# A change to a kernel

A Trainium2 kernel in Tile. Each change is traced through the code before it is run; then its result is given, and at the end why.

## The inputs

The reference program's inputs, by name, type and shape:

~~~text
x: float32 [8, 256, 256]
ctx_2048: float32 [8, 77, 512]
mask_BxS2_ik0: int32 [8, 77]
g_xattn: float32 [2]
g_ffn: float32 [2]
L0_xattn_b: float32 [1]
L0_ffn_gate_w: float32 [64, 256]
L0_ffn_gate_bias: float32 [64]
L0_ffn_Wg: float32 [64, 176, 256]
L0_ffn_Wu: float32 [64, 176, 256]
L0_ffn_Wd: float32 [64, 256, 176]
L0_ffn_Sg: float32 [352, 256]
L0_ffn_Su: float32 [352, 256]
L0_ffn_Sd: float32 [256, 352]
L1_xattn_w_qkv: float32 [768, 256]
L1_xattn_w_proj: float32 [256, 256]
L1_xattn_b_proj: float32 [256]
L1_ffn_norm_w: float32 [256]
L1_ffn_w1: float32 [1024, 256]
L1_ffn_w3: float32 [1024, 256]
L1_ffn_w2: float32 [256, 1024]
L1_ffn_gate_w: float32 [8, 256]
L1_ffn_a1: float32 [8, 16, 256]
L1_ffn_b1: float32 [8, 1024, 16]
L1_ffn_a3: float32 [8, 16, 256]
L1_ffn_b3: float32 [8, 1024, 16]
L1_ffn_a2: float32 [8, 16, 1024]
L1_ffn_b2: float32 [8, 256, 16]
~~~

## The kernel

This version passes the check below. Parts that the changes do not touch are left out, as marked.

~~~python
import numpy as np
from contextlib import ExitStack
import concourse.bass as bass
import concourse.tile as tile
from concourse import mybir
from concourse.masks import make_identity
from concourse._compat import with_exitstack
F32 = mybir.dt.float32
F32R = mybir.dt.float32r
BF = mybir.dt.bfloat16
F16 = mybir.dt.float16
I32 = mybir.dt.int32
# ... lines 13 to 15 left out
PSUM = bass.MemoryType.PSUM
P = 128
B, S, D = 8, 256, 256
T = B * S
NT = T // P
KC = 77
KP = 78
E, EI, TOPK = 64, 176, 8
# ... lines 24 to 34 stand in the diff
    return ap.to_broadcast(shape)
class K:
    pass
def consts(k):
# ... lines 39 to 48 left out
    k.iota = cp.tile([P, NSP + U], F16, name="iota")
    nc.gpsimd.iota(k.iota, pattern=[[1, NSP + U]], base=0, channel_multiplier=0,
                   allow_small_or_imprecise_dtypes=True)
    k.tokid = cp.tile([P, NT], F32, name="tokid")
    nc.gpsimd.iota(k.tokid, pattern=[[P, NT]], base=0, channel_multiplier=1,
# ... lines 54 to 59 left out
    nc.sync.dma_start(g[:, 0:2], k.gx.partition_broadcast(P))
    nc.sync.dma_start(g[:, 2:4], k.gf.partition_broadcast(P))
    k.tg = cp.tile([P, 4], F32, name="tg")
    nc.scalar.activation(k.tg, g, AF.Tanh)
    k.bb = cp.tile([P, 1], F32, name="bb")
    nc.sync.dma_start(k.bb, k.b0.partition_broadcast(P))
def lnstats(k, xt, pool, n=2):
    nc = k.nc
    st = pool.tile([P, n, 6], F32, name="lnst")
# ... lines 69 to 74 left out
    nc.vector.tensor_scalar(ve, mv[:, :, 1], 1e-5, None, ALU.add)
# ... lines 76 to 78 left out
def phase1(k, tc):
    nc = k.nc
    with ExitStack() as ctx:
        wp = ctx.enter_context(tc.tile_pool(name="p1w", bufs=1))
# ... lines 83 to 88 stand in the diff
        psT = ctx.enter_context(tc.tile_pool(name="psT", bufs=1, space=PSUM))
        mski = wp.tile([1, B, KC], I32, name="mski")
        mskb = wp.tile([1, B, 4, KC], BF, name="mskb")
# ... lines 92 to 99 left out
        def xload(a, b):
            nc.sync.dma_start(k.x1[:, 2 * a:2 * b, :], k.x[a * S:b * S, :].rearrange("(n p) d -> p n d", p=P))
# ... lines 102 to 104 left out
        nc.scalar.dma_start(vst, k.v)
        xload(1, 3)
        consts(k)
# ... lines 108 to 114 stand in the diff
                js = slice(32 * j, 32 * j + 32)
                nc.scalar.copy(kbd[b][js, :, j, :], kst[js, b])
            nc.gpsimd.memset(vaug[b][:, :, 32:33], 1.0)
            nc.gpsimd.tensor_copy(vaug[b][:, :, 0:32], vst[:, b].rearrange("q (h d) -> q h d", h=8))
        for j in range(2):
            nc.vector.tensor_scalar(mskb[:, :, j, :], mski, 1.0, 1e30, ALU.subtract, ALU.mult)
# ... lines 121 to 127 left out
        st = {}
        def rows(b, nm, scale):
            xt = k.x1[:, 2 * b:2 * b + 2, :]
            mv, rs = lnstats(k, xt, sp)
            if scale:
                nc.vector.tensor_scalar(rs, rs, scale, None, ALU.mult)
            h = bp.tile([P, 2, D], F32, name=nm)
            if not scale and b < HB:
                for j in range(2):
                    nc.gpsimd.tensor_scalar(h[:, j, :], xt[:, j, :], mv[:, j, 0:1], rs[:, j:j + 1], ALU.subtract, ALU.mult)
                return h
            nb = sp.tile([P, 2], F32, name="nb")
            nc.vector.scalar_tensor_tensor(nb, mv[:, :, 0], -1.0, rs, ALU.mult, ALU.mult)
            for j in range(2):
                nc.scalar.activation(h[:, j, :], xt[:, j, :], AF.Identity, bias=nb[:, j:j + 1], scale=rs[:, j:j + 1])
            return h
        def turn(h, dst):
            tp = psT.tile([P, 2, S], F32, name="tp")
            for c in range(2):
                for j in range(2):
                    nc.tensor.transpose(tp[:, c, j * P:(j + 1) * P], h[:, j, c * P:(c + 1) * P], k.identf)
            nc.scalar.copy(dst, tp)
# ... lines 150 to 156 left out
        def scores(u):
            b, j = u // 2, u % 2
            qT = st['qT', b]
            sps = psS.tile([P, 2, 512], F32, name="sps")
            for c in range(2):
                nc.tensor.matmul(sps[:, c, 0:308], k.onesb[0:1, :],
                                 mskb[0:1, b, :, :].rearrange("p a b -> p (a b)"), start=True, stop=False)
                nc.tensor.matmul(sps[:, c, 0:308], qT[:, c, j * P:(j + 1) * P],
                                 kbd[b][:, c].rearrange("p a q -> p (a q)"), start=False, stop=True)
            sv = sps[:, :, 0:308].rearrange("p c (h q) -> p c h q", h=4)
            nm = sp.tile([P, 2, 4], F32, name="nm")
            nc.vector.tensor_reduce(nm, sv, AX.X, ALU.max, negate=True)
            nc.vector.tensor_scalar(nm, nm, k.bb, k.bb, ALU.subtract, ALU.add)
# ... lines 170 to 173 left out
        def turn_p(u):
            ee = st.pop(('ee', u))
            st['p', u] = []
            for g in range(2):
                pt = psP.tile([KC, 4, P], F32, name=f"pt{g}")
                for hh in range(4):
                    nc.tensor.transpose(pt[:, hh, :], ee[:, 4 * g + hh, :], k.identf)
                pts = bp.tile([KC, 4, P], F32, name=f"pts{g}")
                (nc.vector.tensor_copy if g and u < PU else nc.scalar.copy)(pts, pt)
# ... lines 183 to 199 left out
        def r2(b):
            lg = psT.tile([P, 2, E], F32, name="tp")
# ... lines 202 to 206 left out
            nc.scalar.activation(sl, lg, AF.Exp, scale=-1.0)
            nc.vector.tensor_scalar(sl, sl, 1.0, None, ALU.add)
            nc.vector.reciprocal(sl, sl)
        def s0(q):
            scr = scq[:, q % 2]
            sf = bp.tile([P, 4, E], F32, name="sf", bufs=1)
            nc.vector.tensor_tensor(sf, scr, gbias.unsqueeze(1).to_broadcast([P, 4, E]), ALU.add)
# ... lines 214 to 230 left out
            nc.vector.tensor_tensor(gsx[:, :, 0:8], M1.rearrange("p (t g) o -> p t (g o)", t=4),
                                    m1.rearrange("p (t g) o -> p t (g o)", t=4), ALU.add)
            st['sf'] = sf
        def s1(q):
# ... lines 235 to 243 left out
            nc.vector.tensor_tensor(mk.rearrange("p t (g a) -> p (t g) a", a=8),
                                    sf.rearrange("p t (g a) -> p (t g) a", a=8),
                                    gm.rearrange("p t g -> p (t g)").unsqueeze(2).to_broadcast([P, 32, 8]), ALU.mult)
            nc.vector.tensor_scalar(mk, mk, 0.0, None, ALU.add)
            st['mk'] = mk
        def s2(q):
# ... lines 250 to 258 left out
            rk = psT.tile([P, 4, E], F32, name="tp")
            for j in range(4):
# ... lines 261 to 263 left out
                nc.vector.tensor_tensor(cum[:, t + 1, :], cum[:, t, :], selb[:, t, :], ALU.add)
            nc.scalar.copy(k.rank[:, 4 * q:4 * q + 4, :], rk)
        def s3(q):
            ws = bp.tile([P, 4, E], F32, name="ws", bufs=1)
            nc.vector.tensor_tensor(ws, k.sel[:, 4 * q:4 * q + 4, :], scq[:, q % 2], ALU.mult)
            den = sp.tile([P, 4], F32, name="den")
            nc.vector.tensor_reduce(den, ws, AX.X, ALU.add)
            nc.vector.tensor_scalar(den, den, 1e-20, None, ALU.add)
            nc.vector.reciprocal(den, den)
            nc.vector.tensor_scalar(den, den, 2.5, k.tg[:, 2:3], ALU.mult, ALU.mult)
            w = bp.tile([P, 4, E], F32, name="w", bufs=1)
            nc.vector.tensor_tensor(w, ws, den.unsqueeze(2).to_broadcast([P, 4, E]), ALU.mult)
            nc.sync.dma_start(k.hd[q * 512:(q + 1) * 512, D:].rearrange("(n p) e -> p n e", p=P), w)
# ... lines 277 to 283 stand in the diff
            if n % 2 == 0 and b + 1 < B:
                q0(b + 1)
                operands(b + 1)
            if 1 <= n <= NT:
                turn_p(n - 1)
            if 2 <= n <= NT + 1:
# ... lines 290 to 292 left out
            for lag, f in ((4, r0), (5, r1), (6, r2)):
                if n >= lag and (n - lag) % 2 == 0 and (n - lag) // 2 < B:
                    f((n - lag) // 2)
# ... lines 296 to 334 stand in the diff
        sp = ctx.enter_context(tc.tile_pool(name="ds", bufs=1))
        op = ctx.enter_context(tc.tile_pool(name="do", bufs=3))
        tp = ctx.enter_context(tc.tile_pool(name="dt", bufs=1))
# ... lines 338 to 343 stand in the diff
        nbi = sp.tile([P, E], I32, name="nbi")
        nc.vector.tensor_scalar(nbi, cnt, 127.0, None, ALU.add)
# ... lines 346 to 350 left out
        nc.vector.tensor_tensor_scan(inc, k.ones64, nbf, 0.0, ALU.mult, ALU.add)
        bs = sp.tile([P, E], F32, name="bs")
        nc.vector.tensor_tensor(bs, inc, nbf, ALU.subtract)
        nc.vector.tensor_scalar(bs, bs, 128.0, 1.0 + U * P, ALU.mult, ALU.add)
        hf = sp.tile([P, NT, 8, 2], F16, name="hf")
        lf = sp.tile([P, NT, 8, 2], F16, name="lf")
        ip = ps.tile([P, NSP], F32, name="ip")
        io = k.iota.rearrange("p (c d) -> p c d", d=2)
        for q in range(4):
            qs = slice(4 * q, 4 * q + 4)
            pe = k.pe[:, qs]
            nc.vector.tensor_tensor(pe, k.rank[:, qs], bs.unsqueeze(1).to_broadcast([P, 4, E]), ALU.add)
            nc.vector.tensor_tensor(pe, pe, k.sel[:, qs], ALU.mult)
            for t in range(4 * q, 4 * q + 4):
                nc.vector.max(k.v8[:, t, :], k.pe[:, t, :])
            nc.vector.tensor_scalar(k.posi[:, qs], k.v8[:, qs], -1.0, None, ALU.add)
            hi = op.tile([P, 4, 8], I32, name="hi")
            lo = op.tile([P, 4, 8], I32, name="lo")
            nc.vector.tensor_single_scalar(hi, k.posi[:, qs], 7, ALU.arith_shift_right)
            nc.vector.tensor_single_scalar(lo, k.posi[:, qs], 127, ALU.bitwise_and)
            nc.vector.tensor_copy(hf[:, qs], hi.unsqueeze(3).to_broadcast([P, 4, 8, 2]))
            nc.vector.tensor_copy(lf[:, qs], lo.unsqueeze(3).to_broadcast([P, 4, 8, 2]))
            for t in range(4 * q, 4 * q + 4):
                a = op.tile([P, 8, NSP], F16, name="oa")
                nc.vector.tensor_tensor(a.rearrange("p j (c d) -> p j c d", d=2),
                                        io[:, U // 2:].unsqueeze(1).to_broadcast([P, 8, NSP // 2, 2]),
                                        hf[:, t].unsqueeze(2).to_broadcast([P, 8, NSP // 2, 2]), ALU.is_equal)
                o = op.tile([P, 8, P], F16, name="ob")
                nc.vector.tensor_tensor(o.rearrange("p j (c d) -> p j c d", d=2),
                                        io[:, 0:P // 2].unsqueeze(1).to_broadcast([P, 8, P // 2, 2]),
# ... lines 381 to 391 stand in the diff
        nc.vector.tensor_single_scalar(k.nit, tot[:, 1:2], 2, ALU.arith_shift_right)
        nc.vector.tensor_single_scalar(tot[:, 1:2], k.nit, 2, ALU.arith_shift_left)
        nc.vector.tensor_tensor(tot[:, 1:2], tot[:, 1:2], tot[:, 0:1], ALU.subtract)
        nc.vector.tensor_copy(k.nb, nbi[0:1, :])
        nc.vector.tensor_tensor(k.nb[:, E - 1:E], nbi[0:1, E - 1:E], tot[:, 1:2], ALU.add)
# ... lines 397 to 401 left out
def expert_parts(x, j):
# ... lines 403 to 405 left out
    return slice(0, P if j < 2 else EH), slice(a, a + n), slice(o + a, o + a + n)
def experts(k, tc):
    nc = k.nc
    with ExitStack() as ctx:
# ... lines 410 to 419 stand in the diff
        sg = s.tile([P, EI], F32, name="sg")
        hm = s.tile([P, EI], F32, name="hm")
# ... lines 422 to 424 left out
        tp = p.tile([P, 2, P], F32, name="tp")
        gu = [p.tile([P, 2 * EI], F32, name=f"gu{i}") for i in range(3)]
        hp = p.tile([EH, 2, P], F32, name="hp")
        yp = p.tile([P, D], F32, name="yp")
        z = s.tile([P, D], F32, name="z")
        nc.gpsimd.memset(z, 0.0)
# ... lines 431 to 437 stand in the diff
        sx = [tc.alloc_semaphore(f"e_x{i}") for i in range(U)]
        sy = [tc.alloc_semaphore(f"e_y{i}") for i in range(2)]
# ... lines 440 to 443 left out
        def counter(e, c):
            v = e.alloc_register("slot")
            e.reg_mov(v, c)
            return v, lambda: e.reg_add(v, v, 1)
        def nest(e, first, rest, end=None, second=None, only=None):
            n = {}
            def load(x):
                r = [e.alloc_register(f"n{x + i}") for i in range(8)]
                e.reg_load(r, k.nb[0:1, x:x + 8])
                for i in range(8):
                    n[x + i] = e.snap(r[i], donate=True, min_val=1, max_val=T // P + U - 1)
# ... lines 455 to 477 left out
        with tc.tile_critical(), nc.Block() as block:
            @block.sync
            def _(e):
                for x in range(RL, E):
                    if x >= RL + 2:
                        e.wait_ge(S["wv"], x - RL - 1)
                    for (o, i), q in zip(expert_load(k, x), (sgu, swd)):
                        e.dma_start(o, i).then_inc(q[x % RL], 16)
                n = e.value_load(k.nit[0:1, 0:1], min_val=1, max_val=NIT)
                with e.If(n < NIT):
                    c = e.alloc_register("zeroed")
                    e.reg_mov(c, 0)
                    with e.Fori(n, NIT, 1) as t:
                        e.reg_add(c, c, 16)
                        e.dma_start(k.yd[bass.ds(t * U * P + U * P, U * P), :].rearrange("(n p) d -> p n d", p=P),
                                    z.unsqueeze(1).to_broadcast([P, U, D])).then_inc(S["sz"], 16)
                    e.wait_ge(S["sz"], c)
                    e.sem_inc(S["js"], 1)
            @block.gpsimd
            def _(e):
# ... lines 498 to 504 stand in the diff
                    e.sem_inc(S["gx"], 1)
                def store(row, h, c):
# ... lines 507 to 513 stand in the diff
                e.tensor_copy(ix, k.idx[:, 0:U]).then_inc(S["ix"], 1)
                e.wait_ge(S["ix"], 1)
                for u in range(U):
# ... lines 517 to 519 left out
                with e.Fori(0, n, 1) as t:
                    c = e.snap(t * 16 + 16)
                    for u in range(U):
                        if u < U - 1:
                            ready(u + 1, c)
                        e.tensor_copy(ix[:, u:u + 1], k.idx[:, bass.ds(t * U + U + u, 1)]).then_inc(S["ix"], 1)
                        e.wait_ge(S["ix"], t * U + u + 2)
                        if u == 1:
                            stored(1, c)
                            store(t * U * P, 0, t * U + 5)
# ... lines 530 to 536 stand in the diff
                for u in range(1, U):
                    ready(u, n * 16 + 16)
                stored(1, n * 16 + 16)
                store(n * U * P, 0, n * U + 5)
                store(n * U * P + 2 * P, 1, n * U + 7)
# ... lines 542 to 544 left out
            def _(e):
                begin(e, "p")
                v, step = counter(e, 4)
                def rows():
                    for c in range(2):
                        i = e.transpose(tp[:, c, :], xs[:, c * P:(c + 1) * P], k.identf)
                    i.then_inc(S["pt"], 1)
                def hidden():
                    e.wait_ge(S["vm"], v)
                    for c in range(2):
                        i = e.transpose(hp[:, c, :], hm[:, c * EH:(c + 1) * EH], k.identf)
                    i.then_inc(S["ph"], 1)
                def down(x):
                    h = [wh[x % RH][0:EH, 4 * EI + c * D:4 * EI + (c + 1) * D] for c in range(2)]
                    l = [wl[x % RH][0:EH, 4 * EI + c * D:4 * EI + (c + 1) * D] for c in range(2)]
                    e.wait_ge(S["ah"], v)
                    for c in range(2):
                        e.matmul(yp, hh[:, c, :], h[c], start=(c == 0), stop=False)
                        e.matmul(yp, hh[:, c, :], l[c], start=False, stop=False)
                    e.wait_ge(S["vh"], v)
                    for c in range(2):
                        i = e.matmul(yp, hl[:, c, :], h[c], start=False, stop=(c == 1))
                    i.then_inc(S["pd"], 1)
                def slot(x, q):
                    h = [wh[x % RH][:, c * 2 * EI:(c + 1) * 2 * EI] for c in range(2)]
                    l = [wl[x % RH][:, c * 2 * EI:(c + 1) * 2 * EI] for c in range(2)]
                    e.wait_ge(S["ax"], v)
# ... lines 572 to 586 stand in the diff
                nest(e, slot, slot, down)
                hidden()
                e.wait_ge(S["ay"], v)
                step()
                down(E - 1)
            @block.scalar
            def _(e):
# ... lines 594 to 600 stand in the diff
                        return
                    if x >= RL and j % 2 == 0:
                        e.wait_ge((sgu if j == 0 else swd)[x % RL], 16 * (x // RL))
                    r, a, b = expert_parts(x, j)
                    e.activation(wh[x % RH][r, a], raw[r, b], AF.Copy).then_inc(S["wa"], 1)
                def split_rows(c):
                    e.wait_ge(S["pt"], c)
                    e.activation(xh, tp, AF.Copy).then_inc(S["ax"], 1)
# ... lines 609 to 614 stand in the diff
                    e.activation(ys[:, at], yp, AF.Copy).then_inc(S["ay"], 1)
# ... lines 616 to 660 stand in the diff
                    e.wait_ge(S["wa"], 4 * (x - 2) + j + 1)
                    r, a, b = expert_parts(x, j)
                    i = e.tensor_tensor(wl[x % RH][r, a], raw[r, b], wh[x % RH].bitcast(F32)[r, a], ALU.subtract)
                    if j == 3:
                        i.then_inc(S["wv"], 1)
                def split_rows(c):
                    e.wait_ge(S["ax"], c)
                    e.tensor_tensor(xl, tp, xh.bitcast(F32), ALU.subtract).then_inc(S["vx"], 1)
                def split_hidden():
                    e.wait_ge(S["ah"], v)
# ... lines 671 to 695 stand in the diff
def split(k, hi, lo, src, sc=1.0, eng='act'):
    nc = k.nc
    if eng == 'act':
        nc.scalar.activation(hi, src, AF.Copy, scale=sc)
    else:
        nc.vector.tensor_scalar(hi, src, sc, None, ALU.mult)
    if sc == 1.0:
        nc.vector.tensor_tensor(lo, src, hi.bitcast(F32), ALU.subtract)
    else:
        nc.vector.scalar_tensor_tensor(lo, src, sc, hi.bitcast(F32), ALU.mult, ALU.subtract)
# ... lines 706 to 710 left out
def attn1(k, tc):
    nc = k.nc
    with ExitStack() as ctx:
        zp = ctx.enter_context(tc.tile_pool(name="az", bufs=2))
        sp = ctx.enter_context(tc.tile_pool(name="as", bufs=4))
        rp = {i: ctx.enter_context(tc.tile_pool(name=f"a{i}", bufs=1)) for i in (1, 0, 2)}
        bp = ctx.enter_context(tc.tile_pool(name="ab", bufs=2))
        dp = ctx.enter_context(tc.tile_pool(name="ad", bufs=2, space=bass.MemoryType.DRAM))
        psM = ctx.enter_context(tc.tile_pool(name="aM", bufs=2, space=PSUM))
# ... lines 720 to 725 stand in the diff
        wqh = bp.tile([P, 2, 768], F32R, name="wqh", bufs=1)
        wql = bp.tile([P, 2, 768], F32R, name="wql", bufs=1)
        wph = zp.tile([P, 2, D], F32R, name="wph", bufs=1)
        wpl = zp.tile([P, 2, D], F32R, name="wpl", bufs=1)
# ... lines 730 to 739 left out
        gw1 = zp.tile([P, 2, 8], F32, name="gw1", bufs=1)
        nc.sync.dma_start(gw1, k.gate1T.rearrange("(c p) e -> p c e", p=P))
        nw = zp.tile([P, 2], F32, name="nw", bufs=1)
        nc.sync.dma_start(nw, k.normw.rearrange("(c p) -> p c", p=P))
        io8 = zp.tile([P, 8], F32, name="io8", bufs=1)
# ... lines 745 to 750 stand in the diff
        for i in range(NB3):
            a = rp[i].tile([P, 8, KP + S], F32R, name=f"kT{i}")
            kTs.append(a)
# ... lines 754 to 757 left out
            a = rp[i].tile([P, 16, 32], F32, name=f"vc{i}")
            vcs.append(a)
        def ring(i, copy):
            for o in (32, 96):
                copy(kTs[i][o:o + 32].rearrange("p a b -> p (a b)"), k.onesb[o:o + 32, 0:1].to_broadcast([32, 8 * (KP + S)]))
# ... lines 763 to 766 left out
        turns = [0, 1, 2, 0, 1, 3] * 4
        for t in range(2, NT, 2):
            turns += [t, t + 1, t + 2, t + 3][:NT - t] * 4
        seen = [0] * NT
        def gather(i):
# ... lines 772 to 780 stand in the diff
                nc.sync.dma_start(dr[u], t.bitcast(F32).rearrange("p c q -> p (c q)"))
            for j, u in enumerate(order):
                for par in range(2):
# ... lines 784 to 786 left out
        def split_(hi, lo, src, sc=1.0):
            nc.scalar.activation(hi, src, AF.Copy, scale=sc)
            yield
            if sc == 1.0:
                nc.vector.tensor_tensor(lo, src, hi.bitcast(F32), ALU.subtract)
            else:
                nc.vector.scalar_tensor_tensor(lo, src, sc, hi.bitcast(F32), ALU.mult, ALU.subtract)
        def rows(h, xt, mv, rs):
            nb = sp.tile([P, 2], F32, name="nb")
            nc.vector.scalar_tensor_tensor(nb, mv[:, :, 0], -1.0, rs, ALU.mult, ALU.mult)
            for j in range(2):
                nc.scalar.activation(h[:, j, :], xt[:, j, :], AF.Identity, bias=nb[:, j:j + 1], scale=rs[:, j:j + 1])
        def prep(b):
            i = b % NB3
            xt = k.x1[:, 2 * b:2 * b + 2, :]
# ... lines 802 to 807 left out
            def pd():
                st[b, 'k'] = bp.tile([P, 2, KP], F32, name="kraw", bufs=1)
                nc.sync.dma_start(st[b, 'k'], k.kTp[b])
                yield
            def p0():
# ... lines 813 to 815 left out
                yield
                h = st[b, 'h'] = zp.tile([P, 2, D], F32, name="h")
                rows(h, xt, mv, rs)
                for j in range(2):
                    nc.gpsimd.tensor_tensor(xt[:, j, :], xt[:, j, :], bpr, ALU.add)
            def p1():
                h = st.pop((b, 'h'))
                tp = psM.tile([P, 2, S], F32, name="m")
                for c in range(2):
                    for j in range(2):
                        nc.tensor.transpose(tp[:, c, j * P:(j + 1) * P], h[:, j, c * P:(c + 1) * P], k.identf)
                yield from split_(hh, hl, tp)
            def qk(w):
                m = psM.tile([P, 2, S], F32, name="m")
                for u in range(2):
                    o = slice(w * 256 + u * P, w * 256 + (u + 1) * P)
# ... lines 832 to 835 left out
            def p2():
# ... lines 837 to 839 left out
                yield from split_(qh, ql, m, 0.25)
                spread(qTs[i], qh, ql, 2 * S, "q", (0, 0, 1))
            def p3():
                m = qk(1)
                yield from split_(kh[:, :, KP:], kl[:, :, KP:], m)
                spread(kTs[i], kh, kl, 2 * (KP + S), "k", (0, 1, 0))
            def p4():
                nc.sync.dma_start(vcs[i][0:KC, :, 0:16], k.v[:, b].rearrange("q (h d) -> q h d", h=16))
                m = psM.tile([P, 2, 256], F32, name="m")
                for j in range(2):
                    for c in range(2):
                        js = slice(j * P, (j + 1) * P)
# ... lines 852 to 883 left out
        def scores(b, n):
# ... lines 885 to 889 left out
                sc = psT.tile([P, 2, S], F32, name="ss")[0:KC]
# ... lines 891 to 894 left out
            ss = psT.tile([P, 2, S], F32, name="ss")
# ... lines 896 to 919 left out
        def fin(b):
# ... lines 921 to 962 left out
            def f1():
                h = st.pop((b, 'f'))
                tp = psM.tile([P, 2, S], F32, name="m")
                for c in range(2):
                    for j in range(2):
                        nc.tensor.transpose(tp[:, c, j * P:(j + 1) * P], h[:, j, c * P:(c + 1) * P], k.identf)
                for c in range(2):
                    nc.scalar.activation(ts[:, c, :], tp[:, c, :], AF.Copy, scale=nw[:, c:c + 1])
                yield
            def f2():
# ... lines 973 to 977 left out
                yield
# ... lines 979 to 983 left out
                nc.vector.tensor_tensor(e, lg, mxx.unsqueeze(2).to_broadcast([P, 2, 8]), ALU.add)
                nc.scalar.activation(e, e, AF.Exp)
            def f3():
                yield
                e, t = st['fe'], 2 * b - 2
                sm = sp.tile([P, 4], F32, name="fsm", bufs=2)
                nc.vector.tensor_reduce(sm, e, AX.X, ALU.add)
                nc.vector.reciprocal(sm, sm)
                pr = sp.tile([P, 4, 8], F32, name="fpr", bufs=2)
                nc.vector.tensor_tensor(pr, e, sm.unsqueeze(2).to_broadcast([P, 4, 8]), ALU.mult)
# ... lines 994 to 1001 left out
                nc.vector.tensor_tensor(dn, v[:, :, 0], v[:, :, 1], ALU.add)
                nc.vector.reciprocal(dn, dn)
                wn = st['wn'] = sp.tile([P, 4, 2], F32, name="fwn", bufs=2)
                nc.vector.tensor_tensor(wn, v[:, :, 0:2], dn.unsqueeze(2).to_broadcast([P, 4, 2]), ALU.mult)
# ... lines 1006 to 1008 left out
                ex = st['ex'] = zp.tile([P, 4, 2, 8 * 16], BF, name="fex", bufs=1)
                nc.gpsimd.tensor_copy(ex.rearrange("p a b (c d) -> p (a b c) d", d=16),
                                      oh.rearrange("p a b -> p (a b)").unsqueeze(2).to_broadcast([P, 64, 16]))
            def f4():
                ex = st['ex']
                for i in range(2):
# ... lines 1015 to 1019 left out
                    nc.scalar.copy(k.mk[:, 0:2, o:o + S], mp)
                wp_ = psM.tile([8, P], F32, name="m")
                nc.tensor.transpose(wp_, st['wn'].rearrange("p t k -> p (t k)"), k.identf)
                yield
                wt = sp.tile([8, P], F32, name="fwt", bufs=2)
                nc.scalar.copy(wt, wp_)
                nc.sync.dma_start(k.wd[2 * b - 2:2 * b + 2].rearrange("t k q -> (t k) q"), wt)
            (a0, a1, a2), (c0, c1, c2) = L
            return dict(b00=a0, b01=c0, b10=a1, b11=c1, b20=a2, b21=c2, f0=f0, f1=f1, f2=f2, f3=f3, f4=f4)
        def run(*pieces):
            for p in pieces:
                list(p() or ())
        head = [(h, j) for h in range(20) for j in range(2)]
        A = {0: prep(0), 1: prep(1)}
        ring(0, nc.scalar.copy)
        ring(1, nc.scalar.copy)
        ring(2, nc.vector.tensor_copy)
# ... lines 1037 to 1043 stand in the diff
            mf0(0)
            run(A[1]['p2'], A[1]['p3'], A[1]['p4'])
            mf1(0)
            for h, j in head[32:]:
                smax(h // 16, h % 16, j)
        for t in pcs:
            nc.gpsimd.memset(t[64:128], 0.0)
        PS = {-14: 'pd', -6: 'p0', -2: 'p1', -1: 'p2', 3: 'p3', 7: 'p4'}
# ... lines 1052 to 1054 left out
        with tc.manual_schedule(engines={mybir.EngineType.PE}):
            for n in range(-14, NG + 25):
                new = []
                if n + LEAD < len(turns):
                    gather(n + LEAD)
                for lag, p in PS.items():
                    c = (n - lag) // 16 + 2
                    if (n - lag) % 16 == 0 and c < B:
                        if p == 'pd':
                            A[c] = prep(c)
                        new.append(A[c][p])
# ... lines 1066 to 1072 left out
                live = [g for g in new if next(g, live) is not live] + live
# ... lines 1074 to 1091 left out
                live = [g for g in live if next(g, live) is not live]
            while live:
                live = [g for g in live if next(g, live) is not live]
def ffn1(k, tc):
    nc = k.nc
    FC = 8
    NG = T // 512
    with ExitStack() as ctx:
        p0, p1, p2, p3, p4 = [ctx.enter_context(tc.tile_pool(name=f"f{i}", bufs=1)) for i in range(5)]
        pso = ctx.enter_context(tc.tile_pool(name="fo", bufs=1, space=PSUM))
        psh = [ctx.enter_context(tc.tile_pool(name=f"fh{i}", bufs=2, space=PSUM)) for i in range(2)]
        psq = ctx.enter_context(tc.tile_pool(name="fqp", bufs=1, space=PSUM))
        wh, wl = [[p.tile([P, 1152], F32R, name=f"{n}{f}") for f, p in enumerate((p3, p4, p1, p1, p1, p0, p0, p0))]
                  for n in ("wh", "wl")]
        uh = p4.tile([P, 768], F32R, name="uh")
        ul = p4.tile([P, 768], F32R, name="ul")
        G = {}
        def rows(g):
            sl = slice(g * 512, (g + 1) * 512)
            if g % 2:
                t = [k.fwp.tile([P, 1152], F32R, name="fst")[:, 0:1024].rearrange("p (c q) -> p c q", c=2) for i in range(2)]
            else:
                t = [p4.tile([P, 2, 512], F32R, name=n) for n in ("th", "tl")]
# ... lines 1115 to 1169 left out
        def down(g, f):
# ... lines 1171 to 1175 left out
            at = p1.tile([P, 512], F32, name="at", bufs=1)
# ... lines 1177 to 1232 left out
    t = k.fwp.tile([P, 1152], F32, name="fst")
# ... lines 1234 to 1242 left out
    u = k.fwp.tile([P, 768], F32, name="fst0", bufs=1)
# ... lines 1244 to 1248 left out
def body(ctx, tc, aps, out, dbg=None, upto=9):
# ... lines 1250 to 1255 left out
    k.dpool = ctx.enter_context(tc.tile_pool(name="dpool", bufs=1, space=bass.MemoryType.DRAM))
    pp = ctx.enter_context(tc.tile_pool(name="persist", bufs=1))
    k.hT = k.ts = pp.tile([P, 2, T], F32, name="hT")
    k.x1 = pp.tile([P, NT, D], F32, name="x1")
    k.posi = pp.tile([P, NT, 8], I32, name="posi")
    k.hd = k.dpool.tile([T, DW], F32, name="hd")
    k.wd = k.dpool.tile([NT, 2, P], F32, name="wd")
    k.yd = k.dpool.tile([(NIT + 1) * U * P, D], F32, name="yd")
    with ExitStack() as c2:
# ... lines 1265 to 1276 left out
        k.shp = c2.enter_context(tc.tile_pool(name="shw", bufs=1))
# ... lines 1278 to 1291 left out
    k.fwp = ctx.enter_context(tc.tile_pool(name="fweights", bufs=2))
# ... lines 1293 to 1300 left out
    ctx = f('ctx_2048')
# ... lines 1302 to 1341 left out
~~~

## The check

Each version is built for the chip and then run in the instruction-level simulator with its race detector on. The run must end, and the outputs must be finite and agree with the reference within bounds. A version can fail by a data race, a semaphore race, a deadlock, NaN or inf, wrong values, a read of memory that it has not written, or a refusal by the build. The simulator fills memory that was never written with NaN and refuses most reads of bytes that still belong to an earlier tile. Tile gives a tile its slot at its first write; tiles of one tag take their slots in the order in which the code first writes them, while other ready work may be reordered; a deadlock over slots is found when the kernel is built.

## Change 1, to the kernel above

~~~diff
--- before.py
+++ after.py
@@ -24,11 +24,13 @@
 EH = EI // 2
 SI = 352
 DW = D + E
+DS = 2 * D
 U = 4
 NIT = ((T * TOPK + E * (P - 1)) // P + U - 1) // U
 NSP = (NIT + 1) * U
 EW = 4 * EI + 2 * D
 RH, RL = 4, 6
+SP1, SP2 = 2, 2
 SC0 = 32 ** -0.5
 HB, PU = 0, 11
 def bc(ap, shape):
@@ -83,6 +85,7 @@
         sp = ctx.enter_context(tc.tile_pool(name="p1s", bufs=4))
         bp = ctx.enter_context(tc.tile_pool(name="p1b", bufs=2))
         ep = ctx.enter_context(tc.tile_pool(name="p1e", bufs=1))
+        xp = ctx.enter_context(tc.tile_pool(name="p1x", bufs=1))
         psS = ctx.enter_context(tc.tile_pool(name="psS", bufs=2, space=PSUM))
         psP = ctx.enter_context(tc.tile_pool(name="psP", bufs=1, space=PSUM))
         psO = ctx.enter_context(tc.tile_pool(name="psO", bufs=1, space=PSUM))
@@ -108,7 +111,8 @@
         nc.sync.dma_start(gw, k.gateT.rearrange("(c p) e -> p c e", p=P))
         nc.sync.dma_start(gbias, k.gb.partition_broadcast(P))
         xload(3, 8)
-        shared_load(k)
+        a, b = [k.shp.tile([P, 2 * SI], F32, name=f"sgu{c}") for c in range(2)]
+        shared_load(k, a, b, k.shp.tile([P, 3 * D], F32, name="sd"))
         def operands(b):
             nc.gpsimd.memset(kbd[b], 0.0)
             for j in range(4):
@@ -277,7 +281,14 @@
         q0(0)
         operands(0)
         q1(0)
-        for n in range(NT + 13):
+        def shtiles(n):
+            if n == "g":
+                t = psS.tile([P, 2, 512], F32, name="sps")
+                return t[:, 0], t[:, 1]
+            if n == "yp":
+                return psP.tile([P, D], F32, name="pt0")
+            return xp.tile([P, 4, D] if n == "y" else [P, 512], F32, name=f"x{n}")
+        def step(n):
             u, b = n, n // 2
             if u < NT:
                 scores(u)
@@ -296,39 +307,61 @@
             for lag, f in ((9, s0), (10, s1), (11, s2), (12, s3)):
                 if n >= lag and (n - lag) % 4 == 0 and (n - lag) // 4 < 4:
                     f((n - lag) // 4)
+        for n in range(NT + 1):
+            step(n)
+        sh = shared(k, shtiles, 0, False)
+        with tc.manual_schedule(engines={mybir.EngineType.PE}):
+            for n in range(NT + 1, NT + 13):
+                spend(sh, SP1)
+                step(n)
+            spend(sh, 99)
 SCH = [(0, 118), (118, 118), (236, 116)]
-def shared_load(k):
+def shared_load(k, a, b, d):
     nc = k.nc
-    k.sgu = [k.shp.tile([P, 2, SI], F32, name=f"sgu{c}") for c in range(2)]
-    k.sd = k.shp.tile([P, 3, D], F32, name="sd")
+    k.sgu, k.sd = [t[:, 0:2 * SI].rearrange("p (w i) -> p w i", w=2) for t in (a, b)], d
     for c in range(2):
         nc.sync.dma_start(k.sgu[c][:, 0, :], k.sgT[c * P:(c + 1) * P, :])
         nc.sync.dma_start(k.sgu[c][:, 1, :], k.suT[c * P:(c + 1) * P, :])
     for m, (o, n) in enumerate(SCH):
-        nc.sync.dma_start(k.sd[0:n, m, :], k.sdT[o:o + n, :])
-def shared(k, tp, psh, psy, g):
+        nc.sync.dma_start(k.sd[0:n, m * D:(m + 1) * D], k.sdT[o:o + n, :])
+def shared(k, tiles, g, dve):
     nc = k.nc
     at = []
     for m, (o, n) in enumerate(SCH):
-        gu = [psh.tile([P, 512], F32, name=f"g{w}") for w in range(2)]
+        gu = tiles("g")
         for w in range(2):
             for c in range(2):
                 nc.tensor.matmul(gu[w][0:n, :], k.sgu[c][:, w, o:o + n], k.hT[:, c, g * 512:(g + 1) * 512],
                                  start=(c == 0), stop=(c == 1))
-        sg = tp.tile([P, 512], F32, name="sg", bufs=2)
+                yield
+        sg = tiles("sg")
         nc.scalar.activation(sg[0:n], gu[0][0:n], AF.Silu)
-        up = tp.tile([P, 512], F32, name="up", bufs=2)
-        nc.scalar.activation(up[0:n], gu[1][0:n], AF.Copy, scale=k.tg[0:n, 2:3])
-        a = tp.tile([P, 512], F32, name=f"at{m}", bufs=2)
-        nc.gpsimd.tensor_tensor(a[0:n], sg[0:n], up[0:n], ALU.mult)
+        a = tiles(m)
+        if dve:
+            nc.vector.tensor_tensor(a[0:n], sg[0:n], gu[1][0:n], ALU.mult)
+        else:
+            up = tiles("up")
+            nc.scalar.activation(up[0:n], gu[1][0:n], AF.Copy, scale=k.tg[0:n, 2:3])
+            nc.gpsimd.tensor_tensor(a[0:n], sg[0:n], up[0:n], ALU.mult)
         at.append(a)
-    y = tp.tile([P, 4, D], F32, name="y", bufs=2)
+    y = None if dve else tiles("y")
     for j in range(4):
-        yp = psy.tile([P, D], F32, name="yp")
+        yp = tiles("yp")
         for m, (o, n) in enumerate(SCH):
-            nc.tensor.matmul(yp, at[m][0:n, j * P:(j + 1) * P], k.sd[0:n, m, :], start=(m == 0), stop=(m == 2))
-        nc.scalar.copy(y[:, j], yp)
-    nc.gpsimd.dma_start(out=k.x1[:, 4 * g:4 * g + 4, :], in_=y, accum_op=ALU.add)
+            nc.tensor.matmul(yp, at[m][0:n, j * P:(j + 1) * P], k.sd[0:n, m * D:(m + 1) * D], start=(m == 0), stop=(m == 2))
+            if m == 1:
+                yield
+        xr = k.x1[:, 4 * g + j, :]
+        if dve:
+            nc.vector.scalar_tensor_tensor(xr, yp, k.tg[:, 2:3], xr, ALU.mult, ALU.add)
+        else:
+            nc.scalar.copy(y[:, j], yp)
+        yield
+    if not dve:
+        nc.gpsimd.dma_start(out=k.x1[:, 4 * g:4 * g + 4, :], in_=y, accum_op=ALU.add)
+def spend(g, n):
+    for _ in range(n):
+        next(g, None)
 def dispatch(k, tc):
     nc = k.nc
     with ExitStack() as ctx:
@@ -338,6 +371,14 @@
         psh = ctx.enter_context(tc.tile_pool(name="dpg", bufs=2, space=PSUM))
         psy = ctx.enter_context(tc.tile_pool(name="dpy", bufs=2, space=PSUM))
         ps = ctx.enter_context(tc.tile_pool(name="dps", bufs=1, space=PSUM))
+        def shtiles(n):
+            if n == "g":
+                return [psh.tile([P, 512], F32, name=f"g{w}") for w in range(2)]
+            if n == "yp":
+                return psy.tile([P, D], F32, name="yp")
+            return tp.tile([P, 4, D] if n == "y" else [P, 512], F32, name=f"x{n}")
+        sh = shared(k, shtiles, 1, False)
+        ctx.enter_context(tc.manual_schedule(engines={mybir.EngineType.PE}))
         cend = k.cum[:, NT, :]
         cnt = ps.tile([P, E], F32, name="cnt")
         nc.tensor.matmul(cnt, k.onesb, cend, start=True, stop=True)
@@ -381,11 +422,11 @@
                                         lf[:, t].unsqueeze(2).to_broadcast([P, 8, P // 2, 2]), ALU.is_equal)
                 ot = op.tile([P, 8, P], F16, name="ot")
                 nc.scalar.activation(ot, o, AF.Copy, scale=k.tokid[:, t:t + 1])
+                spend(sh, SP2)
                 for j in range(8):
                     nc.tensor.matmul(ip, ot[:, j], a[:, j], start=(t == 0 and j == 0), stop=(t == NT - 1 and j == 7))
+        spend(sh, 99)
         nc.vector.tensor_copy(k.idx, ip)
-        for g in range(T // 512):
-            shared(k, tp, psh, psy, g)
         tot = sp.tile([1, 2], I32, name="tot")
         nc.vector.tensor_copy(tot[:, 0:1], inc[0:1, E - 1:E])
         nc.vector.tensor_scalar(tot[:, 1:2], inc[0:1, E - 1:E], U - 1.0, None, ALU.add)
@@ -410,10 +451,9 @@
         s = ctx.enter_context(tc.tile_pool(name="ex", bufs=1))
         p = ctx.enter_context(tc.tile_pool(name="exp", bufs=1, space=PSUM))
         wh, wl, raw = k.wh, k.wl, k.raw
-        xg = s.tile([P, U * DW], F32, name="xg")
-        ys = s.tile([P, U * D], F32, name="ys")
+        xg = s.tile([P, U * DS], F32, name="xg")
+        ys = s.tile([P, U * DS], F32, name="ys")
         ix = s.tile([P, U], I32, name="ix")
-        wr = s.tile([P, U * E], F32, name="wr")
         xs = s.tile([P, D], F32, name="xs")
         xh = s.tile([P, 2, P], F32R, name="xh")
         xl = s.tile([P, 2, P], F32R, name="xl")
@@ -431,7 +471,7 @@
         nc.vector.memset(hm, 0.0)
         nc.vector.memset(yp, 0.0)
         nc.gpsimd.memset(ys, 0.0)
-        start = dict(pt=2, pg=3, ph=3, pd=4, as_=4, ax=3, ac=2, ah=4, ay=5, vm=4, vx=3, vh=4, vc=2, gx=1, gy=3)
+        start = dict(pt=3, pg=3, ph=3, pd=4, as_=4, ax=3, ac=2, ah=4, ay=5, vm=4, vx=3, vh=4, vc=4, gx=2, gy=3)
         S = {n: tc.alloc_semaphore("e_" + n) for n in list(start) + ["wa", "wv", "ix", "sz", "jp", "js"]}
         sgu = [tc.alloc_semaphore(f"e_gu{i}") for i in range(RL)]
         swd = [tc.alloc_semaphore(f"e_wd{i}") for i in range(RL)]
@@ -498,7 +538,7 @@
                 begin(e, "g")
                 n = e.value_load(k.nit[0:1, 0:1], min_val=1, max_val=NIT)
                 def gather(u):
-                    e.indirect_dma_start(out=xg[:, u * DW:(u + 1) * DW], out_offset=None, in_=k.hd,
+                    e.indirect_dma_start(out=xg[:, u * DS:u * DS + DW], out_offset=None, in_=k.hd,
                                          in_offset=bass.IndirectOffsetOnAxis(ap=ix[:, u:u + 1], axis=0)).then_inc(sx[u], 16)
                 def ready(u, c):
                     e.wait_ge(sx[u], c)
@@ -507,7 +547,7 @@
                     e.wait_ge(S["ay"], c)
                     e.sem_inc(S["jp"], 1)
                     e.dma_start(k.yd[bass.ds(row, 2 * P), :].rearrange("(n p) d -> p n d", p=P),
-                                ys[:, h * 2 * D:(h + 1) * 2 * D].rearrange("p (n d) -> p n d", n=2)).then_inc(sy[h], 16)
+                                ys[:, h * 2 * DS:(h + 1) * 2 * DS].rearrange("p (n d) -> p n d", n=2)[:, :, 0:D]).then_inc(sy[h], 16)
                 def stored(h, c):
                     e.wait_ge(sy[h], c)
                     e.sem_inc(S["gy"], 2)
@@ -530,7 +570,7 @@
                         if u == 3:
                             stored(0, c)
                             store(t * U * P + 2 * P, 1, t * U + 7)
-                        e.wait_ge(S["vc"], t * U + u + 3)
+                        e.wait_ge(S["vc"], t * U + u + 5)
                         e.sem_inc(S["jp"], 1)
                         gather(u)
                     ready(0, c + 16)
@@ -572,15 +612,15 @@
                     for c in range(2):
                         e.matmul(gu[q], xh[:, c, :], h[c], start=(c == 0), stop=False)
                     hidden()
-                    e.wait_ge(S["vx"], v)
                     for c in range(2):
                         e.matmul(gu[q], xh[:, c, :], l[c], start=False, stop=False)
+                    e.wait_ge(S["vx"], v)
                     for c in range(2):
                         i = e.matmul(gu[q], xl[:, c, :], h[c], start=False, stop=(c == 1))
                     i.then_inc(S["pg"], 1)
-                    e.wait_ge(S["ay"], v)
                     e.wait_ge(S["ac"], v)
                     rows()
+                    e.wait_ge(S["ay"], v)
                     step()
                 e.wait_ge(S["ac"], 3)
                 rows()
@@ -594,7 +634,7 @@
                 begin(e, "a")
                 v, step = counter(e, 4)
                 ro = e.alloc_register("ring")
-                e.reg_mov(ro, 2)
+                e.reg_mov(ro, 2 * DS)
                 e.activation(dum, k.identf[:, 0:1], AF.Silu)
                 def part(x, j):
                     if x >= E:
@@ -609,6 +649,8 @@
                 def take_rows(c, at):
                     e.wait_ge(S["gx"], c)
                     e.activation(xs, xg[:, at], AF.Copy).then_inc(S["ac"], 1)
+                def place():
+                    return bass.ds(e.snap(ro, min_val=0, max_val=(U - 1) * DS), D)
                 def put_y(at):
                     e.wait_ge(S["pd"], v)
                     e.wait_ge(S["gy"], v)
@@ -616,45 +658,47 @@
                 def split_hidden():
                     e.wait_ge(S["ph"], v)
                     e.activation(hh, hp, AF.Copy).then_inc(S["ah"], 1)
-                def place(w=D):
-                    return bass.ds(e.snap(ro, min_val=0, max_val=U - 1) * w, D)
                 def bump():
-                    step()
-                    e.reg_add(ro, ro, 1)
-                    e.reg_alu(ro, ro, U - 1, ALU.bitwise_and)
+                    e.reg_add(ro, ro, DS)
+                    e.reg_alu(ro, ro, U * DS - 1, ALU.bitwise_and)
                 def slot(x, q, p0=None, p1=None):
-                    put_y(place())
+                    at = place()
+                    put_y(at)
                     split_hidden()
                     if p0:
                         part(*p0)
                     e.wait_ge(S["pg"], v)
                     e.activation(sg, gu[q][:, 0:EI], AF.Silu).then_inc(S["as_"], 1)
+                    step()
                     split_rows(v)
-                    take_rows(v, place(DW))
+                    take_rows(v, at)
                     bump()
                     if p1:
                         part(*p1)
                 def only(x):
                     part(x + 2, 2)
                     part(x + 2, 3)
-                take_rows(2, slice(0, D))
-                split_rows(3)
-                take_rows(3, slice(DW, DW + D))
+                take_rows(3, slice(0, D))
+                split_rows(4)
+                take_rows(4, slice(DS, DS + D))
                 nest(e, lambda x, q: slot(x, q, (x + 2, 0), (x + 2, 1)), slot,
                      second=lambda x, q: slot(x, q, (x + 2, 2), (x + 2, 3)), only=only)
                 put_y(place())
                 split_hidden()
+                step()
                 bump()
                 put_y(place())
             @block.vector
             def _(e):
                 begin(e, "v")
                 v, step = counter(e, 5)
-                ro, r2 = e.alloc_register("ring"), e.alloc_register("next")
+                ro = e.alloc_register("ring")
                 e.reg_mov(ro, 0)
-                def take_weights(c, u):
-                    e.wait_ge(S["ac"], c)
-                    e.tensor_copy(wr[:, bass.ds(u * E, E)], xg[:, bass.ds(u * DW + D, E)]).then_inc(S["vc"], 1)
+                def place():
+                    return e.snap(ro, min_val=0, max_val=(U - 1) * DS)
+                def take_weights():
+                    at = place()
+                    e.tensor_copy(ys[:, D:][:, bass.ds(at, E)], xg[:, D:][:, bass.ds(at, E)]).then_inc(S["vc"], 1)
                 def part(x, j):
                     if x < 2 or x >= E:
                         return
@@ -671,25 +715,24 @@
                     e.tensor_tensor(hl, hp, hh.bitcast(F32), ALU.subtract).then_inc(S["vh"], 1)
                 def slot(x, q, p0=None, p1=None):
                     split_hidden()
+                    e.wait_ge(S["vc"], v)
                     e.wait_ge(S["as_"], v)
-                    w = wr[:, bass.ds(e.snap(ro, min_val=0, max_val=U - 1) * E + x, 1)]
+                    w = ys[:, D + x:][:, bass.ds(place(), 1)]
                     e.scalar_tensor_tensor(hm, sg, w, gu[q][:, EI:2 * EI], ALU.mult, ALU.mult).then_inc(S["vm"], 1)
+                    e.reg_add(ro, ro, DS)
+                    e.reg_alu(ro, ro, U * DS - 1, ALU.bitwise_and)
                     split_rows(v)
+                    step()
+                    take_weights()
                     if p0:
                         part(*p0)
-                    e.reg_alu(r2, ro, 2, ALU.bitwise_xor)
-                    take_weights(v, e.snap(r2, min_val=0, max_val=U - 1))
                     if p1:
                         part(*p1)
-                    step()
-                    e.reg_add(ro, ro, 1)
-                    e.reg_alu(ro, ro, U - 1, ALU.bitwise_and)
                 def only(x):
                     part(x + 2, 1)
                     part(x + 2, 2)
-                take_weights(3, 0)
                 split_rows(4)
-                take_weights(4, 1)
+                take_weights()
                 nest(e, lambda x, q: slot(x, q, (x + 1, 3), (x + 2, 0)), slot,
                      second=lambda x, q: slot(x, q, (x + 2, 1), (x + 2, 2)), only=only)
                 split_hidden()
@@ -720,6 +763,7 @@
         psS = ctx.enter_context(tc.tile_pool(name="aS", bufs=3, space=PSUM))
         psT = ctx.enter_context(tc.tile_pool(name="aT", bufs=2, space=PSUM))
         psV = ctx.enter_context(tc.tile_pool(name="aV", bufs=1, space=PSUM))
+        shared_load(k, *[k.fwp.tile([P, 1152], F32, name="fst") for c in range(2)], k.fwp.tile([P, 768], F32, name="fst0", bufs=1))
         bpr = zp.tile([P, D], F32, name="bpr", bufs=1)
         nc.sync.dma_start(bpr, k.bproj.partition_broadcast(P))
         nc.vector.tensor_scalar(bpr, bpr, k.tg[:, 1:2], None, ALU.mult)
@@ -745,6 +789,12 @@
         nc.vector.tensor_copy(io8, k.iota[:, 0:8])
         st = {}
         pcs = [rp[1].tile([P, 2, S], F32, name=f"pc{i}") for i in range(3)]
+        def shtiles(n):
+            if n == "g":
+                return [psS.tile([P, 512], F32, name="s") for w in range(2)]
+            if n == "yp":
+                return psT.tile([P, D], F32, name="ss")
+            return zp.tile([P, 512], F32, name="h") if n == "sg" else pcs[n].rearrange("p a b -> p (a b)")
         NB3 = 3
         LEAD = 70
         kTs, qTs, vas, vcs = [], [], [], []
@@ -772,9 +822,13 @@
             t = turns[i]
             j = seen[t]
             seen[t] += 1
-            nc.gpsimd.indirect_dma_start(out=k.x1[:, t, :], out_offset=None, in_=k.yd,
-                                         in_offset=bass.IndirectOffsetOnAxis(ap=k.posi[:, t, j:j + 1], axis=0),
-                                         compute_op=ALU.add)
+            ins = nc.gpsimd.indirect_dma_start(out=k.x1[:, t, :], out_offset=None, in_=k.yd,
+                                               in_offset=bass.IndirectOffsetOnAxis(ap=k.posi[:, t, j:j + 1], axis=0),
+                                               compute_op=ALU.add).ins
+            if i:
+                tc.add_manual_dep(ins, st['g'], mybir.DependencyInfo(mybir.DependencyClass.NoSync, mybir.DependencyReason.DATA),
+                                  reason="turns")
+            st['g'] = ins.name
         def spread(dst, hi, lo, n, nm, order):
             dr = dp.tile([2, P, n], F32, name="sp" + nm)
             for u, t in enumerate((hi, lo)):
@@ -1037,7 +1091,10 @@
         for i in range(LEAD - 14):
             gather(i)
         with tc.manual_schedule(engines={mybir.EngineType.PE}):
-            run(A[0]['pd'], A[0]['p0'], A[1]['pd'], A[0]['p1'], A[0]['p2'], A[0]['p3'], A[0]['p4'])
+            run(A[0]['pd'])
+            for g in (2, 3):
+                run(lambda: shared(k, shtiles, g, True))
+            run(A[0]['p0'], A[1]['pd'], A[0]['p1'], A[0]['p2'], A[0]['p3'], A[0]['p4'])
             run(A[1]['p0'], A[1]['p1'])
             for h, j in head[:32]:
                 smax(h // 16, h % 16, j)
~~~

### Trace

1. The diff, hunk by hunk.
- Constants: `DS = 512`, `SP1, SP2 = 2, 2`.
- phase1: pool `p1x`. Weight tiles from `k.shp` go into `shared_load`. `step(n)` is split from the loop, with PE order manual from n = 17 and `shared` g=0 interleaved through tags `sps`, `pt0` and `x*`.
- `shared` becomes a generator with a DVE form, and `k.sd` becomes flat.
- dispatch: PE manual, g=1 interleaved before the `ip` matmuls, the old loop of four groups removed.
- experts: `xg` and `ys` are [P, 2048], `wr` is gone and weights go to `ys` columns D..D+E of each slot. Starts are pt=3, vc=4, gx=2. Steps and waits move on PE, ACT, DVE and Pool.
- attn1: weights reloaded into `fst`, `fst`, `fst0`; g=2,3 run through tags `s`, `ss`, `h` and tiles `pcs`; gathers are chained by a manual dependency.

2. phase1 tags. `scores(u)` last runs at n=15 and `turn_p(n - 1)` at n=16, so from n=17 `sps` (2 buffers) and `pt0` (1) have no later user than the generator. The generator yields 3×4 + 4×2 = 20 times, and 12 steps at 2 give 24, with `spend(sh, 99)` behind. m=0 takes one `sps`, the other goes to m=1, and m=2 needs the first one back. Its readers, Silu and the scaled copy, are emitted on resumption before m=1's matmuls. The PE order therefore has no cycle here. `xsg` and `xup` have one buffer each, and the Pool multiply that frees them precedes the next writes in the code.

3. Split accumulation. `yp` yields after m=1 and stops at m=2. Could a `start=True` elsewhere clear its bits? The Trainium skill's PSUM page says first_mm clears only the output's bank on the written quadrants. Each PSUM tile is padded to a bank, so `yp`, and likewise `ip`, keeps its bits.

4. Inputs of g=0: `k.hT[:, :, 0:512]` belongs to batches 0 and 1, whose row stages r0..r2 fall at n = 4 to 8, long before n=17. `y` is written for all four j before the accumulating DMA. `k.tg` scales `up` here and `yp` in the DVE form: one scale each.

5. dispatch. Tags `g0`, `g1` have two buffers each and `yp` two, plus `cnt` and `ip`: 4+2+2 = 8 banks. 16×2 spends cover 20 yields. The single-buffer SBUF tags are read before the next write, as in step 2. `k.sgu` is still the `shp` load. `at` tiles are x0, x1, x2, so all three live together through the down matmuls.

6. experts, first values. ACT runs `take_rows(3, slice(0, D))`: gx starts at 2 and the first `ready(0)` makes 3; ac becomes 3. PE waits ac≥3, `rows()` makes pt 4. `split_rows(4)` passes, ax 4. `take_rows(4)` reads slot 1 and makes ac 4. DVE `split_rows(4)` makes vx 4. PE's first slot has v=4: ax≥4, vx≥4, ac≥4 all meet.
ACT slot: `pg`≥4, then `step()`, then `split_rows(5)` on the second `rows` (pt 5), then `take_rows(5, at)` at ring 1024, slot 2. `at` is snapped before `bump`, so it is still right.

7. `take_weights` lost `e.wait_ge(S["ac"], c)`. Does it read `xg` before the gather lands? The first call follows DVE's `e.wait_ge(S["ax"], c)` with 4. ax=4 needs pt=4, which needs ac=3, which needs gx=3, which needs `sx[0]`. Slot 0 is ordered through semaphores alone. In DVE slot v=5, `split_rows(5)` gives ac=4 by the same chain, and slot 1 is copied. A middle trip, DVE v=9: ro has wrapped to 0 for the weight being used, and the next copy is slot 1 behind ax≥9, hence ac≥8, which is row 5 in slot 1. Right.

8. Weight read after write on DVE: the Trainium skill's VectorE page warns that DRAIN does not cover a per-partition scalar just written. `e.wait_ge(S["vc"], v)` closes it: vc starts 4, the first copy makes 5, and the first slot has v=5; after `step()` the next copy makes 6 for v=6.

9. Pool's overwrite: `e.wait_ge(S["vc"], t * U + u + 5)`. t=0,u=0 asks 5, the copy of slot 0; ACT's read of slot 0 is older by step 7. u=3 asks 8, slot 3. The last trip asks N+4 for N slots, and DVE makes N+5. Is there a cycle, now that the copy runs one ahead rather than two? At u=3, vc=8 needs DVE slot 3, thus pt=7, thus ac≥6, thus gx≥6 from `ready(3)` at u=2, and ACT's put_y with v=6 needs gy≥6, given by `stored(0)` just before (5 then 7). `ready(0, c + 16)` is not needed for that. The store of half 1 asks ay≥7, the second put_y, whose gy≥5 came at u=1. No cycle.

10. PE reorder. `xh`×`l` now runs before `vx`. Did that wait guard `wl`? DVE's parts come after `split_rows(v)` in both versions, so vx never promised the next `wl`; its guard must lie in `nest`, whose middle lines are left out. `rows()` before the ay wait rewrites `tp`, whose readers gave ax≥v and vx≥v earlier in the slot. `down` still has ay ahead, and `ah` follows put_y on ACT's in-order queue.

11. Bounds and overlap. `ys[:, D + x:][:, bass.ds(place(), 1)]`: 1536+1 within 1792-63 = 1729. 1536+64 fits 1792. The mask 2047 wraps 1536+512 to 0. The store takes `[:, :, 0:D]` of stride 512, disjoint from D..D+64, and ACT's y columns are disjoint too. Same-slot weight rewriting comes four slots later, behind DVE's own `vc` waits. `ys` is zeroed before.

12. Space: experts grow by 3072+4096-1024 = 6 KiB and phase1 by 14 KiB; neither total can be formed from the printed lines.

13. attn1 weights. 704 ≤ 1152, and `fst0` is 768 = 3×256; two `fst` fill the two buffers. A prefetch of `fst` held from before attn1 would block, but its call sites are left out. Tag `s` in `psS` is likewise not visible elsewhere; with three one-bank buffers, two per m can rotate.

14. attn1 data. `pcs` tiles are whole tiles reused under tracking, and the memset of rows 64..127 follows later in code. `gu[1]` is the only PSUM input of the DVE multiply, and `yp` the only one of the final add: legal. Tiles 8..15 of `x1` are updated after 56 gathers; turns 0..55 reach tile 7 at most (24 + 16 + 16). Later gathers and `p0` readers are ordered by Tile. `k.hT` is also `k.ts`, and the `ts` writes in `f1` come after these reads.

15. The manual dependency: `ins` first, the previous gather's name second. If this pointed backward it would form a cycle with the x1 ordering. The description of `issue_after`, an edge to the older instruction from the newer, agrees with this argument order. `st['g']` is set at i=0 before use at i=1; no printed line uses that key otherwise.

16. Weighing. No printed line yields a fault. Riskiest is the unguarded-looking `take_weights` read of `xg`, closed by `e.wait_ge(S["ax"], c)` in DVE's `split_rows`. Remaining doubt is slot contention on `fst` or SBUF space, both unseen. The forecast is a pass.

Verdict before the run: it passes the check (chance of passing: 77 in 100).

### Result

The version passed the check.

## Why change 1 passed

A near version failed with a data race:

~~~text
RaceCondition: Single-core race (core 0)
READ(ys_2184) without proper synchronization with prior op WRITE(ys_2184) which is DVE instruction #482, but this READ is only synchronized with DVE instructions through #481.
Prior Instruction I-16112 : DVE TensorCopy out=[dt.float32@ys_2184_set:R[DVE_tmp_33563][[2048, 128], [1, 64]]] in=[dt.float32@xg_2183_set:R[DVE_tmp_33565][[2048, 128], [1, 64]]]  update:S[e_vc]++1
[cut]
~~~

From that version to this one:

~~~diff
--- before.py
+++ after.py
@@ -472,5 +472,5 @@
         nc.vector.memset(yp, 0.0)
         nc.gpsimd.memset(ys, 0.0)
-        start = dict(pt=3, pg=3, ph=3, pd=4, as_=4, ax=3, ac=2, ah=4, ay=5, vm=4, vx=3, vh=4, vc=2, gx=2, gy=3)
+        start = dict(pt=3, pg=3, ph=3, pd=4, as_=4, ax=3, ac=2, ah=4, ay=5, vm=4, vx=3, vh=4, vc=4, gx=2, gy=3)
         S = {n: tc.alloc_semaphore("e_" + n) for n in list(start) + ["wa", "wv", "ix", "sz", "jp", "js"]}
         sgu = [tc.alloc_semaphore(f"e_gu{i}") for i in range(RL)]
@@ -571,5 +571,5 @@
                             stored(0, c)
                             store(t * U * P + 2 * P, 1, t * U + 7)
-                        e.wait_ge(S["vc"], t * U + u + 3)
+                        e.wait_ge(S["vc"], t * U + u + 5)
                         e.sem_inc(S["jp"], 1)
                         gather(u)
@@ -716,4 +716,5 @@
                 def slot(x, q, p0=None, p1=None):
                     split_hidden()
+                    e.wait_ge(S["vc"], v)
                     e.wait_ge(S["as_"], v)
                     w = ys[:, D + x:][:, bass.ds(place(), 1)]
~~~

The easiest place to break was DVE reading back its own weight. `take_weights` writes it into `ys`, and the next slot uses it as scalar `w`. `e.wait_ge(S["vc"], v)` holds this: `vc` starts at 4, the first copy makes 5, and the first slot has v=5.

The near version lacked that wait, started `vc` at 2, and Pool waited for `t * U + u + 3`. Its message names the copy, #482, and says the read is covered only through #481. The reader is not named, but `vc`'s start and Pool's wait move by the same two, so the only wait the repair adds is the one before the `w` read; Pool's store reads other columns of `ys`. The reader is therefore the `w` read. `as_` follows `pg`, which follows `vx` from `split_rows`, and the copy comes just after that. So #481 is likely the `split_rows` subtraction.

The kernel before copied two slots ahead. One more `split_rows` then lay between copy and use, so `as_` covered the copy.

The two rebased counts belong together. With a start of 2, the new wait would ask 5 when only 3 exists. With Pool's old +3, a start of 4 would meet the first wait before any copy.

The rule comes from the message and the repair: same-engine program order does not synchronise this read. The VectorE page agrees that such a read needs a semaphore, but measured that one intervening DVE op removes the stale value. `split_hidden` intervenes here, so chip harm from the near version is unclear (not run).

The trace in hindsight. The forecast was right. Step 8 decided it: its counts, copy to 5 for v=5 and 6 for v=6, hold. The last step ranked the `xg` read as riskiest, while the near version's message concerns `ys`. Step 10 is false in "vx never promised the next `wl`". An expert's first DVE slot issues part `(x + 1, 3)`, so with two or more slots the later slot's `vx` update follows it in DVE order. With a single slot the part comes after that `vx`. Nor must the guard lie in `nest`, as the step says. The moved `xh`×`l` matmuls read the gate and up columns, which by the row ranges in `expert_parts` are parts 0 and 1. DVE issues these during the expert two before, and `hidden()`, just ahead of the matmuls, waits on a `vm` update that follows them in DVE order, given that `nest` takes the experts in turn. Steps 12 and 13 rested on unseen space totals and `fst` call sites, step 15 on an inferred argument order; the pass settles those doubts for the build and simulator.

To carry over. When a copy on VectorE is moved from two slots ahead of its use to one, check that the semaphore chain reaching the reader still starts after the copy. If a wait on the copy's own count is added, recount the start value and every other wait on it.
